# A change to a kernel

A Trainium2 kernel in Tile for eight cores. Each change is traced through the code before it is run; then its result is given, and at the end why.

## The inputs

From the reference program:

~~~python
kernel_name = 'mk_sandwich_d1_jaxref_r8_31ab17'
~~~

The reference program's inputs, by name, type and shape, before any split over the cores:

~~~text
L0_attn_x: bfloat16 [8, 256, 256]
L0_attn_w_qkv: bfloat16 [3072, 256]
L0_attn_w_o: bfloat16 [256, 2048]
L0_attn_qn_g: bfloat16 [128]
L0_attn_qn_b: bfloat16 [128]
L0_attn_kn_g: bfloat16 [128]
L0_attn_kn_b: bfloat16 [128]
L0_ffn_gate_w: bfloat16 [8, 256]
L0_ffn_w_gate: bfloat16 [8, 256, 176]
L0_ffn_w_up: bfloat16 [8, 256, 176]
L0_ffn_w_down: bfloat16 [8, 176, 256]
L0_ffn_shgate_w: bfloat16 [256]
L0_ffn_shw_gate: bfloat16 [256, 352]
L0_ffn_shw_up: bfloat16 [256, 352]
L0_ffn_shw_down: bfloat16 [352, 256]
~~~

## The kernel

This version passes the check below.

~~~python
import numpy as np
import ml_dtypes
import concourse.bass as bass
import concourse.tile as tile
from concourse import mybir
from concourse.libnrt import PhysicalAddress, get_dma_mask_from_physical, logical_to_physical_core_id
BF = mybir.dt.bfloat16
HF = mybir.dt.float16
F32 = mybir.dt.float32
I32 = mybir.dt.int32
ACT = mybir.ActivationFunctionType
OP = mybir.AluOpType
AX = mybir.AxisListType
E, HE, HS = 8, 176, 352
NEH = 14
EPS = 1e-5
MAGIC = float(0x5F3759DF - (1 << 22))
def input_shard_spec():
    return {"L0_attn_x": (("core_a", "core_b", "hbm"), None, None)}
def _constants():
    eye = np.eye(128, dtype=np.float32)
    cen = eye - 1.0 / 128
    R = np.zeros((128, 128), np.float32)
    for d in range(64):
        R[d, d + 64] = -1.0
        R[d + 64, d] = 1.0
    inv = 1.0 / (1000000.0 ** (np.arange(0, 128, 2, dtype=np.float32) / 128))
    fr = np.outer(np.arange(256, dtype=np.float32), inv)
    cos = np.concatenate([np.cos(fr), np.cos(fr)], 1).T
    sin = np.concatenate([np.sin(fr), np.sin(fr)], 1).T
    i = np.arange(128)
    mask = np.where(i[None, :] > i[:, None], -1e30, 0.0).astype(np.float32)
    ones = np.full((128, 128), 1.0 / 128, np.float32)
    pack = np.concatenate([eye, cen, R.T, R, ones, cos, sin], 1)
    packb = np.concatenate([eye, np.zeros_like(mask), mask], 1)
    sel = np.zeros((128, NEH * 128), np.float32)
    for n in range(NEH * 128):
        if n < E * HE:
            sel[n // HE, n] = 1.0
        elif n < E * HE + HS:
            sel[8, n] = 1.0
    return pack.astype(np.float16), packb.astype(ml_dtypes.bfloat16), sel.astype(ml_dtypes.bfloat16)
def _send_to_rank0(tc, cc, slots, src, sem):
    total = 0
    for arm in tc.SwitchCoreId([mybir.EngineType.Pool], n=_arms()):
        rank = arm.logical % 8
        lg0 = arm.logical - rank
        p0 = logical_to_physical_core_id(lg0, arm.node_id_4, trn_type="TRN2")
        mask = get_dma_mask_from_physical(arm.pa.phys, p0)
        pa = PhysicalAddress.from_phys(p0)
        cc.remote_dma(
            slots[:, rank], src, remote_sem=sem, pid=pa.pnc, routing_id=pa.rid, dma_engine_mask=mask
        )
        total += bin(mask).count("1")
    return total
def kernel(tc, ins, outs):
    nc = tc.nc
    x_d = ins["L0_attn_x"]
    wqkv_d = ins["L0_attn_w_qkv"]
    wo_d = ins["L0_attn_w_o"]
    out_d = outs[0]
    pack_np, packb_np, sel_np = _constants()
    pack_d = nc.inline_tensor(pack_np, name="cpack")
    packb_d = nc.inline_tensor(packb_np, name="cpackb")
    sel_d = nc.inline_tensor(sel_np, name="csel")
    with (
        tc.sbuf_pool(name="const", bufs=1) as cp,
        tc.sbuf_pool(name="work", bufs=2) as wp,
        tc.psum_pool(name="psum", bufs=1) as pp,
    ):
        nc.scalar.preload_act_table_set("natural_log_exp_and_others")
        x_sb = cp.tile([128, 2, 256], BF, name="x_sb")
        for n in range(2):
            nc.sync.dma_start(out=x_sb[:, n], in_=x_d[0, n * 128:(n + 1) * 128, :])
        packa = cp.tile([128, 256], HF, name="packa")
        nc.scalar.dma_start(out=packa[:], in_=pack_d[:, 0:256])
        ident, cen = packa[:, 0:128], packa[:, 128:256]
        packc = cp.tile([128, 896], HF, name="packc")
        RT, R, ones = (packc[:, i * 128:(i + 1) * 128] for i in range(3))
        packb = cp.tile([128, 384], BF, name="packb")
        identb, mask = packb[:, 0:128], packb[:, 128:384]
        w_nat = cp.tile([128, 20, 256], BF, name="w_nat")
        wv = wqkv_d[:, :].rearrange("(b p) h -> p b h", p=128)
        nc.sync.dma_start(out=w_nat[:, 16:20], in_=wv[:, 16:20])
        vrow = cp.tile([4, 128], BF, name="vrow")
        for i, n in enumerate(("qn_g", "qn_b", "kn_g", "kn_b")):
            nc.gpsimd.dma_start(out=vrow[i:i + 1, :], in_=ins["L0_attn_" + n][:].unsqueeze(0))
        nc.scalar.dma_start(out=packb[:], in_=packb_d[:, :])
        nc.scalar.dma_start(out=packc[:], in_=pack_d[:, 256:1152])
        nc.sync.dma_start(out=w_nat[:, 0:4], in_=wv[:, 0:4])
        w_vT = cp.tile([128, 2, 512], BF, name="w_vT")
        nc.sync.dma_start(out=w_vT[:], in_=wqkv_d[2560:3072, :], transpose=True)
        nc.sync.dma_start(out=w_nat[:, 4:8], in_=wv[:, 4:8])
        nc.sync.dma_start(out=w_nat[:, 8:16], in_=wv[:, 8:16])
        w_oT = cp.tile([128, 16, 256], BF, name="w_oT")
        nc.sync.dma_start(out=w_oT[:], in_=wo_d[:, :], transpose=True)
        gw = cp.tile([128, 256], BF, name="gw")
        nc.gpsimd.memset(gw[:], 0.0)
        nc.sync.dma_start(out=gw[0:8, :], in_=ins["L0_ffn_gate_w"][:, :])
        nc.sync.dma_start(out=gw[8:9, :], in_=ins["L0_ffn_shgate_w"][:].unsqueeze(0))
        sel = cp.tile([128, NEH * 128], BF, name="sel")
        nc.sync.dma_start(out=sel[:], in_=sel_d[:, :])
        wg = cp.tile([128, 2, NEH * 128], BF, name="wg")
        wu = cp.tile([128, 2, NEH * 128], BF, name="wu")
        wd = cp.tile([128, NEH, 256], BF, name="wd")
        for w, a, b in ((wg, "w_gate", "shw_gate"), (wu, "w_up", "shw_up")):
            nc.gpsimd.memset(w[:, :, 1760:1792], 0.0)
            for c in range(2):
                nc.sync.dma_start(
                    out=w[:, c, 0:1408].rearrange("p (e h) -> p e h", e=8),
                    in_=ins["L0_ffn_" + a][:, c * 128:(c + 1) * 128, :].rearrange("e p h -> p e h"),
                )
            nc.sync.dma_start(
                out=w[:, :, 1408:1760], in_=ins["L0_ffn_" + b][:, :].rearrange("(c p) h -> p c h", p=128)
            )
        nc.gpsimd.memset(wd[:, 13, :], 0.0)
        nc.sync.dma_start(
            out=wd[:, 0:11, :],
            in_=ins["L0_ffn_w_down"][:, :, :].rearrange("e h d -> (e h) d").rearrange("(n p) d -> p n d", p=128),
        )
        shd = ins["L0_ffn_shw_down"]
        nc.sync.dma_start(out=wd[:, 11:13, :], in_=shd[0:256, :].rearrange("(n p) d -> p n d", p=128))
        nc.sync.dma_start(out=wd[0:96, 13, :], in_=shd[256:352, :])
        cbs = []
        for n in range(2):
            cb = cp.tile([128, 128], BF, name=f"cb{n}")
            nc.gpsimd.memset(cb[:], 0.0)
            cbs.append(cb)
        def mm(shape=(128, 512), dt=F32, tag="mm", bufs=3):
            return pp.tile(list(shape), dt, tag=tag, bufs=bufs, name=tag)
        def lnconst(val, name):
            t = cp.tile([128, 1], F32, name=name)
            nc.vector.memset(t[:], val)
            return t
        eps_t = lnconst(EPS, "eps_t")
        lnD_t = lnconst(-0.5 * float(np.log(128.0)), "lnD_t")
        def ln_stats(src, tag, res):
            st = wp.tile([128, 6], F32, name=tag + "st")
            mv = wp.tile([128, 2], F32, name=tag + "mv")
            h = wp.tile([128, 1], F32, name=tag + "h")
            y = wp.tile([128, 1], F32, name=tag + "y")
            a = wp.tile([128, 1], F32, name=tag + "a")
            res += [mv[:, 0:1], y[:]]
            nc.vector.bn_stats(out=st[:], in_=src)
            yield
            nc.vector.bn_aggr(out=mv[:], in_=st[:])
            yield
            nc.vector.tensor_scalar(
                out=h[:], in0=mv[:, 1:2], scalar1=EPS, scalar2=0.5, op0=OP.add, op1=OP.mult
            )
            yield
            nc.vector.tensor_scalar(
                out=y[:].bitcast(I32), in0=h[:].bitcast(I32), scalar1=-0.5, scalar2=MAGIC, op0=OP.mult, op1=OP.add
            )
            yield
            for _ in range(2):
                nc.vector.scalar_tensor_tensor(
                    out=a[:], in0=y[:], scalar=h[:], in1=y[:], op0=OP.mult, op1=OP.mult
                )
                yield
                nc.vector.scalar_tensor_tensor(
                    out=y[:], in0=a[:], scalar=1.5, in1=y[:], op0=OP.subtract, op1=OP.mult
                )
                yield
        def normalise(out, src, res):
            nc.vector.tensor_scalar(
                out=out, in0=src, scalar1=res[0], scalar2=res[1], op0=OP.subtract, op1=OP.mult
            )
        def run(*gens):
            gens = list(gens)
            while gens:
                for g in list(gens):
                    if next(g, "end") == "end":
                        gens.remove(g)
        background = []
        def tick(k=1):
            for _ in range(k):
                while background and next(background[0], "end") == "end":
                    background.pop(0)
        xT = cp.tile([128, 2, 256], HF, name="xT")
        xn = [cp.tile([128, 256], HF, name=f"xn{n}") for n in range(2)]
        def x_norm(n):
            res = []
            yield from ln_stats(x_sb[:, n], f"x{n}", res)
            normalise(xn[n][:], x_sb[:, n], res)
            yield
        def transposed(yT, y, n, copy, tag="T"):
            ps = mm((128, 2, 128), HF, tag, 1)
            for c in range(2):
                nc.tensor.transpose(ps[:, c], y[:, c * 128:(c + 1) * 128], ident)
            copy(yT[:, :, n * 128:(n + 1) * 128], ps[:])
        wT = cp.tile([128, 2, 20 * 128], HF, name="wT")
        def prep_w(b0):
            todo = []
            for hc in range(2):
                ps = mm()
                for j in range(4):
                    nc.tensor.matmul(
                        ps[:, j * 128:(j + 1) * 128], w_nat[:, b0 + j, hc * 128:(hc + 1) * 128], cen,
                        start=True, stop=True,
                    )
                todo.append(lambda copy, hc=hc, ps=ps: copy(wT[:, hc, b0 * 128:(b0 + 4) * 128], ps[:]))
            return todo
        def project4(h0, n):
            ps = mm((128, 4, 128))
            for j in range(4):
                for hc in range(2):
                    nc.tensor.matmul(
                        ps[:, j], wT[:, hc, (h0 + j) * 128:(h0 + j + 1) * 128], xT[:, hc, n * 128:(n + 1) * 128],
                        start=hc == 0, stop=hc == 1,
                    )
            return ps
        AB = {nm: cp.tile([128, 2, 256], HF, name="AB" + nm) for nm in "qk"}
        cT = cp.tile([128, 2, 256], HF, name="cT")
        bbs = {}
        def tables():
            psv = mm((128, 4), BF, "O", 1)
            nc.tensor.transpose(psv[:], vrow[:], identb[0:4, 0:4])
            vecf = cp.tile([128, 4], F32, name="vecf")
            nc.scalar.copy(vecf[:], psv[:])
            cs = packc[:, 384:896].rearrange("p (a t) -> p a t", a=2)
            def table(out, col):
                nc.gpsimd.tensor_scalar(
                    out=out, in0=cs, scalar1=vecf[:, col:col + 1], scalar2=1.0, op0=OP.mult, op1=OP.mult
                )
            table(AB["k"][:], 2)
            for i, nm in ((1, "k"), (0, "q")):
                bbs[i] = cp.tile([128, 2, 256], HF, name="bb" + nm)
                table(bbs[i][:], 2 * i + 1)
            table(AB["q"][:], 0)
        def shifts():
            psc = mm((128, 2, 256), F32, "S", 3)
            for i in range(2):
                nc.tensor.matmul(psc[:, i], ident, bbs[i][:, 0], start=True, stop=False)
                nc.tensor.matmul(psc[:, i], RT, bbs[i][:, 1], start=False, stop=True)
            nc.scalar.copy(cT[:], psc[:])
        kO = cp.tile([128, 2, 4, 256], HF, name="kO")
        def keys(n):
            ts = slice(n * 128, (n + 1) * 128)
            ps = project4(16, n)
            sq = wp.tile([128, 4, 128], BF, name="ksq")
            rb = wp.tile([128, 4, 128], F32, name="krb")
            rbb = wp.tile([128, 4, 128], HF, name="krbb")
            kn = wp.tile([128, 4, 128], HF, name="kn")
            kt = wp.tile([128, 2, 4, 128], HF, name="kt")
            hv = [slice(0, 2), slice(2, 4)]
            for s in hv:
                nc.scalar.activation(out=sq[:, s], in_=ps[:, s], func=ACT.Square)
            yield
            pvs = []
            for s in hv:
                pv = mm((128, 2, 128), F32, "S", 3)
                nc.tensor.matmul(pv[:], ones, sq[:, s], start=True, stop=True)
                pvs.append(pv)
            for s, pv in zip(hv, pvs):
                nc.scalar.activation(out=rb[:, s], in_=pv[:], func=ACT.Ln, bias=eps_t[:])
                nc.scalar.activation(out=rbb[:, s], in_=rb[:, s], func=ACT.Exp, scale=-0.5)
            yield
            for s in hv:
                nc.vector.tensor_tensor(out=kn[:, s], in0=ps[:, s], in1=rbb[:, s], op=OP.mult)
                nc.vector.tensor_tensor(
                    out=kt[:, :, s], in0=kn[:, s].unsqueeze(1).to_broadcast([128, 2, 2, 128]),
                    in1=AB["k"][:, :, ts].unsqueeze(2).to_broadcast([128, 2, 2, 128]), op=OP.mult,
                )
            yield
            ck = cT[:, 1, ts].unsqueeze(1).to_broadcast([128, 2, 128])
            for s in hv:
                for v in range(2):
                    ps2 = mm((128, 2, 128), F32, "S", 3)
                    m1, m2 = ((ident, RT), (R, ident))[v]
                    nc.tensor.matmul(ps2[:], m1, ck, start=True, stop=False)
                    nc.tensor.matmul(ps2[:], m1, kt[:, 0, s], start=False, stop=False)
                    nc.tensor.matmul(ps2[:], m2, kt[:, 1, s], start=False, stop=True)
                    if v == 0:
                        nc.vector.tensor_copy(kO[:, v, s, ts], ps2[:])
                    else:
                        nc.scalar.copy(kO[:, v, s, ts], ps2[:])
                yield
        CK = [cp.tile([128, 4, 128 * (n + 1)], HF, name=f"CK{n}") for n in range(2)]
        def shift_scores(n, half, copies):
            g0 = 2 * half
            ps = mm((128, 2, 128 * (n + 1)), F32, "S", 3)
            for j in range(2):
                nc.tensor.matmul(
                    ps[:, j], cT[:, 0, n * 128:(n + 1) * 128], kO[:, 0, g0 + j, 0:128 * (n + 1)],
                    start=j == 0, stop=j == 1,
                )
            copies[half](CK[n][:, g0:g0 + 2], ps[:])
        V = cp.tile([128, 2, 512], HF, name="V")
        def values(n, copy):
            ps = mm((128, 512), F32, "S", 3)
            for hc in range(2):
                nc.tensor.matmul(
                    ps[:], xT[:, hc, n * 128:(n + 1) * 128], w_vT[:, hc], start=hc == 0, stop=hc == 1
                )
            copy(V[:, n], ps[:])
        attnT = cp.tile([128, 16, 256], HF, name="attnT")
        class Unit:
            def __init__(self, n, g):
                self.n, self.g = n, g
                self.ts = slice(n * 128, (n + 1) * 128)
                self.K = 128 * (n + 1)
            def q_proj(self):
                self.psQ = project4(4 * self.g, self.n)
            def q_square(self):
                self.sq = wp.tile([128, 4, 128], BF, name="qsq", bufs=3)
                nc.scalar.activation(out=self.sq[:], in_=self.psQ[:], func=ACT.Square)
            def q_rope(self, a):
                if a == 0:
                    self.t12 = wp.tile([128, 2, 4, 128], HF, name="t12", bufs=3)
                nc.vector.tensor_tensor(
                    out=self.t12[:, a], in0=self.psQ[:],
                    in1=AB["q"][:, a, self.ts].unsqueeze(1).to_broadcast([128, 4, 128]), op=OP.mult,
                )
            def q_var(self):
                self.pvar = mm((128, 4), F32, "T", 1)
                for j in range(4):
                    nc.tensor.matmul(self.pvar[:, j:j + 1], self.sq[:, j], ones[:, 0:1], start=True, stop=True)
            def q_rstd(self):
                lnv = wp.tile([128, 4], F32, name="lnv")
                nc.scalar.activation(out=lnv[:], in_=self.pvar[:], func=ACT.Ln, bias=eps_t[:])
                self.rs = wp.tile([128, 4], F32, name="qrs", bufs=3)
                nc.scalar.activation(out=self.rs[:], in_=lnv[:], func=ACT.Exp, scale=-0.5, bias=lnD_t[:])
            def q_std(self):
                sd = wp.tile([128, 4], F32, name="qsd")
                nc.vector.scalar_tensor_tensor(
                    out=sd[:], in0=self.pvar[:], scalar=EPS, in1=self.rs[:], op0=OP.add, op1=OP.mult
                )
                self.dg = wp.tile([128, 4, 128], HF, name="dg", bufs=3)
                for j in range(4):
                    nc.gpsimd.tensor_scalar(
                        out=self.dg[:, j], in0=ident, scalar1=sd[:, j:j + 1], scalar2=float(np.sqrt(128.0)),
                        op0=OP.mult, op1=OP.mult,
                    )
            def scores(self, b):
                n, g, K = self.n, self.g, self.K
                if b == 0:
                    self.per = 4 if n == 0 else 2
                    self.psS = []
                    self.mx = wp.tile([128, 4], F32, name="mx")
                    self.nb = wp.tile([128, 4], F32, name="nb")
                    self.rsum = wp.tile([128, 4], F32, name="rsum")
                    self.rinv = wp.tile([128, 4], F32, name="rinv")
                    self.P = wp.tile([128, 4, 256], HF, name="P")
                    self.Pn = wp.tile([128, 4, 256], HF, name="Pn")
                per = self.per
                psS = mm((128, per, K), F32, "S", 3)
                self.psS.append(psS)
                mbc = mask[:, 256 - K:256].unsqueeze(1).to_broadcast([128, per, K])
                nc.tensor.matmul(psS[:], identb, mbc, start=True, stop=False)
                for a in range(2):
                    for j in range(per):
                        nc.tensor.matmul(
                            psS[:, j], self.t12[:, a, b * per + j], kO[:, a, g, 0:K], start=False, stop=False
                        )
                for j in range(per):
                    nc.tensor.matmul(
                        psS[:, j], self.dg[:, b * per + j], CK[n][:, g], start=False, stop=j == per - 1
                    )
            def rowmax(self, b):
                hs = slice(b * self.per, (b + 1) * self.per)
                nc.vector.reduce_max(out=self.mx[:, hs], in_=self.psS[b][:], axis=AX.X)
                tick()
                nc.vector.scalar_tensor_tensor(
                    out=self.nb[:, hs], in0=self.mx[:, hs], scalar=-1.0, in1=self.rs[:, hs], op0=OP.mult, op1=OP.mult
                )
            def exps(self, *heads):
                for h in heads:
                    nc.scalar.activation(
                        out=self.P[:, h, 0:self.K], in_=self.psS[h // self.per][:, h % self.per], func=ACT.Exp,
                        scale=self.rs[:, h:h + 1], bias=self.nb[:, h:h + 1], accum_out=self.rsum[:, h:h + 1],
                    )
            def norm(self, *heads):
                hs = slice(heads[0], heads[-1] + 1)
                nc.vector.reciprocal(out=self.rinv[:, hs], in_=self.rsum[:, hs])
                for h in heads:
                    nc.gpsimd.tensor_scalar(
                        out=self.Pn[:, h, 0:self.K], in0=self.P[:, h, 0:self.K], scalar1=self.rinv[:, h:h + 1],
                        scalar2=1.0, op0=OP.mult, op1=OP.mult,
                    )
            def flip(self):
                n = self.n
                psT = mm((128, n + 1, 4, 128), HF, "T", 1)
                for h in range(4):
                    for jt in range(n + 1):
                        nc.tensor.transpose(psT[:, jt, h], self.Pn[:, h, jt * 128:(jt + 1) * 128], ident)
                self.PT = wp.tile([128, 2, 4, 128], HF, name="PT")
                nc.vector.tensor_copy(self.PT[:, 0:n + 1], psT[:])
            def values(self):
                n, g = self.n, self.g
                psO = mm((128, 4, 128), F32, "O", 1)
                for jt in range(n + 1):
                    nc.tensor.matmul(
                        psO[:], V[:, jt, g * 128:(g + 1) * 128], self.PT[:, jt], start=jt == 0, stop=jt == n
                    )
                nc.scalar.copy(attnT[:, 4 * g:4 * g + 4, self.ts], psO[:])
        x1 = cp.tile([128, 2, 256], F32, name="x1")
        yT = cp.tile([128, 2, 256], HF, name="yT")
        gwT = cp.tile([128, 2, 16], BF, name="gwT")
        routing = {}
        def gate_weights():
            psg = mm((128, 2, 128), BF, "T", 1)
            for c in range(2):
                nc.tensor.transpose(psg[:, c], gw[:, c * 128:(c + 1) * 128], identb)
            nc.vector.tensor_copy(gwT[:], psg[:, :, 0:16])
        def project_out(n, copy):
            ts = slice(n * 128, (n + 1) * 128)
            psA = mm((128, 256), F32, "O", 1)
            for h in range(16):
                nc.tensor.matmul(psA[:], attnT[:, h, ts], w_oT[:, h], start=h == 0, stop=h == 15)
            A = wp.tile([128, 256], F32, name="A")
            nc.scalar.copy(A[:], psA[:])
            yield
            res = []
            yield from ln_stats(A[:], "a", res)
            yy = wp.tile([128, 256], F32, name="yy")
            normalise(yy[:], A[:], res)
            yield
            nc.vector.tensor_tensor(out=x1[:, n], in0=yy[:], in1=x_sb[:, n], op=OP.add)
            yield
            res = []
            yield from ln_stats(x1[:, n], "y", res)
            y = wp.tile([128, 256], HF, name="yn")
            normalise(y[:], x1[:, n], res)
            yield
            transposed(yT, y, n, copy)
            yield
            psl = mm((128, 16), F32, "O", 1)
            for c in range(2):
                nc.tensor.matmul(psl[:], yT[:, c, ts], gwT[:, c, :], start=c == 0, stop=c == 1)
            lg = cp.tile([128, 16], F32, name=f"lg{n}")
            nc.vector.tensor_copy(lg[:], psl[:])
            yield
            m8 = cp.tile([128, 8], F32, name=f"m8{n}")
            nc.vector.max(out=m8[:], in_=lg[:, 0:8])
            yield
            hm = cp.tile([128, 1], F32, name=f"hm{n}")
            nc.vector.tensor_scalar(
                out=hm[:], in0=m8[:, 0:1], scalar1=m8[:, 1:2], scalar2=-0.5, op0=OP.add, op1=OP.mult
            )
            yield
            routing[n] = lg, m8, hm
        combT = cp.tile([128, 256], BF, name="combT")
        def route(n):
            lg, m8, hm = routing[n]
            th = wp.tile([128, 9], F32, name="th")
            nc.scalar.activation(out=th[:, 0:8], in_=lg[:, 0:8], func=ACT.Tanh, bias=hm[:])
            nc.scalar.activation(out=th[:, 8:9], in_=lg[:, 8:9], func=ACT.Tanh, scale=0.5)
            wv_ = wp.tile([128, 9], F32, name="wsel")
            nc.vector.tensor_scalar(out=wv_[:], in0=th[:], scalar1=0.5, scalar2=0.5, op0=OP.mult, op1=OP.add)
            yield
            cb = cbs[n]
            nc.vector.scalar_tensor_tensor(
                out=cb[:, 0:8], in0=lg[:, 0:8], scalar=m8[:, 1:2], in1=wv_[:, 0:8], op0=OP.is_ge, op1=OP.mult
            )
            nc.vector.tensor_copy(cb[:, 8:9], wv_[:, 8:9])
            yield
            psc_ = mm((128, 128), BF, "T", 1)
            nc.tensor.transpose(psc_[:], cb[:], identb)
            nc.vector.tensor_copy(combT[:, n * 128:(n + 1) * 128], psc_[:])
            yield
        hT = cp.tile([128, NEH, 256], BF, name="hT")
        def experts(n):
            ts = slice(n * 128, (n + 1) * 128)
            blocks = [(m0, min(4, NEH - m0)) for m0 in range(0, NEH, 4)]
            sus = []
            for m0, k in blocks:
                psG = mm((128, k, 128))
                psU = mm((128, k, 128))
                for w, ps in ((wg, psG), (wu, psU)):
                    for j in range(k):
                        cs_ = slice((m0 + j) * 128, (m0 + j + 1) * 128)
                        for c in range(2):
                            nc.tensor.matmul(ps[:, j], w[:, c, cs_], yT[:, c, ts], start=c == 0, stop=c == 1)
                sg = wp.tile([128, 4, 128], BF, name="sg")
                nc.scalar.activation(out=sg[:, 0:k], in_=psG[:], func=ACT.Silu)
                su = wp.tile([128, 4, 128], BF, name="su", bufs=8)
                nc.vector.tensor_tensor(out=su[:, 0:k], in0=psU[:], in1=sg[:, 0:k], op=OP.mult)
                sus.append(su)
                yield
            eng = nc.gpsimd if n == 0 else nc.vector
            for (m0, k), su in zip(blocks, sus):
                psC = mm((128, k, 128), F32, "S", 3)
                for j in range(k):
                    cs_ = slice((m0 + j) * 128, (m0 + j + 1) * 128)
                    nc.tensor.matmul(psC[:, j], sel[:, cs_], combT[:, ts], start=True, stop=True)
                cw = wp.tile([128, 4, 128], BF, name="cw", bufs=4)
                nc.scalar.copy(cw[:, 0:k], psC[:])
                eng.tensor_tensor(out=hT[:, m0:m0 + k, ts], in0=cw[:, 0:k], in1=su[:, 0:k], op=OP.mult)
                yield
        o_sb = [cp.tile([128, 256], BF, name=f"o_sb{n}") for n in range(2)]
        def finish(n):
            ts = slice(n * 128, (n + 1) * 128)
            psD = mm((128, 256), F32, "O", 1)
            for m in range(NEH):
                nc.tensor.matmul(psD[:], hT[:, m, ts], wd[:, m], start=m == 0, stop=m == NEH - 1)
            res = []
            yield from ln_stats(psD[:], "d", res)
            yy = wp.tile([128, 256], F32, name="yy")
            normalise(yy[:], psD[:], res)
            yield
            nc.vector.tensor_tensor(out=o_sb[n][:], in0=yy[:], in1=x1[:, n], op=OP.add)
            yield
        every = [cp.tile([128, 8, 256], BF, name=f"every{n}") for n in range(2)]
        sc, ve = nc.scalar.copy, nc.vector.tensor_copy
        ordered = {mybir.EngineType.PE, mybir.EngineType.Activation, mybir.EngineType.DVE, mybir.EngineType.Pool}
        with tc.manual_schedule(engines=ordered):
            wk = prep_w(16)
            wk[0](sc), wk[1](sc)
            tables()
            run(x_norm(0), x_norm(1))
            transposed(xT, xn[0], 0, ve, "T")
            transposed(xT, xn[1], 1, ve, "O")
            units = [Unit(n, g) for n in range(2) for g in range(4)]
            u0, u1 = units[0], units[1]
            k0 = keys(0)
            next(k0)
            w0 = prep_w(0)
            w0[0](ve), w0[1](ve)
            next(k0)
            shifts()
            next(k0)
            u0.q_proj()
            w1 = prep_w(4)
            u0.q_square()
            u0.q_rope(0)
            next(k0)
            u0.q_var()
            u0.q_rstd()
            u0.q_std()
            u0.q_rope(1)
            next(k0)
            w1[0](sc), w1[1](ve)
            shift_scores(0, 0, (ve, ve))
            k1 = keys(1)
            def step(i):
                A, B, C, D = (units[j] if 0 <= j < 8 else None for j in (i + 2, i + 1, i, i - 1))
                if A:
                    A.q_proj()
                    A.q_rope(0)
                    tick()
                    A.q_rope(1)
                    tick()
                if D:
                    D.flip()
                    tick()
                if C:
                    C.exps(0, 1, 2)
                if A:
                    A.q_square()
                if C:
                    C.exps(3)
                    C.norm(0, 1)
                    tick()
                if B:
                    for b in range(1 if B.n == 0 else 2):
                        B.scores(b)
                if C:
                    C.norm(2, 3)
                    tick()
                if A:
                    A.q_var()
                    A.q_rstd()
                if B:
                    B.rowmax(0)
                    tick()
                if A:
                    A.q_std()
                    tick()
                if B and B.n:
                    B.rowmax(1)
                    tick()
                if D:
                    D.values()
            step(-1)
            values(0, sc)
            w2 = prep_w(8)
            w2[0](sc), w2[1](ve)
            shift_scores(0, 1, (ve, ve))
            step(0)
            w3 = prep_w(12)
            w3[0](sc), w3[1](ve)
            next(k1), next(k1)
            step(1)
            next(k1), next(k1), next(k1)
            step(2)
            shift_scores(1, 0, (sc, sc))
            shift_scores(1, 1, (sc, sc))
            values(1, sc)
            gate_weights()
            step(3)
            step(4)
            for e in every:
                nc.gpsimd.memset(e[:, 0, 0:1], 0.0)
            background.append(project_out(0, ve))
            step(5)
            step(6)
            step(7)
            u = units[7]
            while background:
                tick()
            e0 = experts(0)
            next(e0)
            u.flip()
            u.values()
            next(e0)
            po = project_out(1, sc)
            next(po)
            r0 = route(0)
            filler = [e0, e0, r0, r0, r0, e0, e0, e0, e0]
            for j, _ in enumerate(po):
                if j % 2 and filler:
                    next(filler.pop(0))
            for f in filler:
                next(f)
            run(route(1), finish(0), experts(1))
            run(finish(1))
        with tc.collective(
            replica_groups=[list(range(8))], shared_outs=[e[:] for e in every], sems=2
        ) as cc:
            tot = []
            for n in range(2):
                cc.remote_dma_broadcast_einops(
                    every[n][:], o_sb[n][:], remote_sem=cc.sems[n], repeat="R p f -> S p R f"
                )
            for n in range(2):
                cc.wait_inc(cc.sems[n], 16, acquire=[every[n][:]])
        for n in range(2):
            nc.sync.dma_start(
                out=out_d[:, n * 128:(n + 1) * 128, :].rearrange("r p h -> p r h"), in_=every[n][:]
            )
~~~

## The check

Each version is built for the chip and then run in the instruction-level simulator with its race detector on. The run must end, and the outputs must be finite and agree with the reference within bounds. A version can fail by a data race, a semaphore race, a deadlock, NaN or inf, wrong values, a read of memory that it has not written, or a refusal by the build. The simulator fills memory that was never written with NaN and refuses most reads of bytes that still belong to an earlier tile. Tile gives a tile its slot at its first write; tiles of one tag take their slots in the order in which the code first writes them, while other ready work may be reordered; a deadlock over slots is found when the kernel is built.

## Change 1, to the kernel above

~~~diff
--- before.py
+++ after.py
@@ -405,9 +405,12 @@
             nc.vector.tensor_copy(gwT[:], psg[:, :, 0:16])
         def project_out(n, copy):
             ts = slice(n * 128, (n + 1) * 128)
-            psA = mm((128, 256), F32, "O", 1)
+            psA = mm((128, 256))
             for h in range(16):
                 nc.tensor.matmul(psA[:], attnT[:, h, ts], w_oT[:, h], start=h == 0, stop=h == 15)
+                if h == 11:
+                    yield
+            yield
             A = wp.tile([128, 256], F32, name="A")
             nc.scalar.copy(A[:], psA[:])
             yield
@@ -460,11 +463,11 @@
             nc.vector.tensor_copy(combT[:, n * 128:(n + 1) * 128], psc_[:])
             yield
         hT = cp.tile([128, NEH, 256], BF, name="hT")
-        def experts(n):
+        blocks = [(m0, min(4, NEH - m0)) for m0 in range(0, NEH, 4)]
+        sus = {}
+        def gate_up(n):
             ts = slice(n * 128, (n + 1) * 128)
-            blocks = [(m0, min(4, NEH - m0)) for m0 in range(0, NEH, 4)]
-            sus = []
-            for m0, k in blocks:
+            for bi, (m0, k) in enumerate(blocks):
                 psG = mm((128, k, 128))
                 psU = mm((128, k, 128))
                 for w, ps in ((wg, psG), (wu, psU)):
@@ -472,21 +475,24 @@
                         cs_ = slice((m0 + j) * 128, (m0 + j + 1) * 128)
                         for c in range(2):
                             nc.tensor.matmul(ps[:, j], w[:, c, cs_], yT[:, c, ts], start=c == 0, stop=c == 1)
+                yield
                 sg = wp.tile([128, 4, 128], BF, name="sg")
                 nc.scalar.activation(out=sg[:, 0:k], in_=psG[:], func=ACT.Silu)
                 su = wp.tile([128, 4, 128], BF, name="su", bufs=8)
                 nc.vector.tensor_tensor(out=su[:, 0:k], in0=psU[:], in1=sg[:, 0:k], op=OP.mult)
-                sus.append(su)
+                sus[n, bi] = su
                 yield
-            eng = nc.gpsimd if n == 0 else nc.vector
-            for (m0, k), su in zip(blocks, sus):
+        def combine(n, eng):
+            ts = slice(n * 128, (n + 1) * 128)
+            for bi, (m0, k) in enumerate(blocks):
                 psC = mm((128, k, 128), F32, "S", 3)
                 for j in range(k):
                     cs_ = slice((m0 + j) * 128, (m0 + j + 1) * 128)
                     nc.tensor.matmul(psC[:, j], sel[:, cs_], combT[:, ts], start=True, stop=True)
                 cw = wp.tile([128, 4, 128], BF, name="cw", bufs=4)
                 nc.scalar.copy(cw[:, 0:k], psC[:])
-                eng.tensor_tensor(out=hT[:, m0:m0 + k, ts], in0=cw[:, 0:k], in1=su[:, 0:k], op=OP.mult)
+                yield
+                eng.tensor_tensor(out=hT[:, m0:m0 + k, ts], in0=cw[:, 0:k], in1=sus[n, bi][:, 0:k], op=OP.mult)
                 yield
         o_sb = [cp.tile([128, 256], BF, name=f"o_sb{n}") for n in range(2)]
         def finish(n):
@@ -494,8 +500,9 @@
             psD = mm((128, 256), F32, "O", 1)
             for m in range(NEH):
                 nc.tensor.matmul(psD[:], hT[:, m, ts], wd[:, m], start=m == 0, stop=m == NEH - 1)
+            yield
             res = []
-            yield from ln_stats(psD[:], "d", res)
+            yield from ln_stats(psD[:], f"d{n}", res)
             yy = wp.tile([128, 256], F32, name="yy")
             normalise(yy[:], psD[:], res)
             yield
@@ -530,11 +537,30 @@
             u0.q_std()
             u0.q_rope(1)
             next(k0)
-            w1[0](sc), w1[1](ve)
+            w1[0](sc), w1[1](sc)
             shift_scores(0, 0, (ve, ve))
+            u0.scores(0)
+            u0.rowmax(0)
+            u1.q_proj()
+            u1.q_rope(0)
+            u1.q_rope(1)
+            u0.exps(0, 1)
+            u1.q_square()
+            u0.exps(2, 3)
+            u1.q_var()
+            u1.q_rstd()
+            u0.norm(0, 1)
+            u0.norm(2, 3)
+            u1.q_std()
+            values(0, sc)
+            w2 = prep_w(8)
+            w2[0](sc), w2[1](ve)
+            shift_scores(0, 1, (ve, ve))
             k1 = keys(1)
-            def step(i):
+            def step(i, start=None, mid=None, end=None):
                 A, B, C, D = (units[j] if 0 <= j < 8 else None for j in (i + 2, i + 1, i, i - 1))
+                if start:
+                    start()
                 if A:
                     A.q_proj()
                     A.q_rope(0)
@@ -544,18 +570,20 @@
                 if D:
                     D.flip()
                     tick()
-                if C:
+                if i:
                     C.exps(0, 1, 2)
                 if A:
                     A.q_square()
-                if C:
+                if i:
                     C.exps(3)
                     C.norm(0, 1)
                     tick()
+                if mid:
+                    mid()
                 if B:
                     for b in range(1 if B.n == 0 else 2):
                         B.scores(b)
-                if C:
+                if i:
                     C.norm(2, 3)
                     tick()
                 if A:
@@ -572,48 +600,67 @@
                     tick()
                 if D:
                     D.values()
-            step(-1)
-            values(0, sc)
-            w2 = prep_w(8)
-            w2[0](sc), w2[1](ve)
-            shift_scores(0, 1, (ve, ve))
-            step(0)
-            w3 = prep_w(12)
-            w3[0](sc), w3[1](ve)
-            next(k1), next(k1)
-            step(1)
-            next(k1), next(k1), next(k1)
-            step(2)
-            shift_scores(1, 0, (sc, sc))
-            shift_scores(1, 1, (sc, sc))
-            values(1, sc)
-            gate_weights()
+                if end:
+                    end()
+            def after0():
+                w3 = prep_w(12)
+                w3[0](sc), w3[1](ve)
+                next(k1)
+            def in2():
+                next(k1), next(k1)
+            def after2():
+                shift_scores(1, 0, (sc, sc))
+                shift_scores(1, 1, (sc, sc))
+                values(1, sc)
+                gate_weights()
+            step(0, end=after0)
+            step(1, mid=lambda: next(k1), end=lambda: next(k1))
+            step(2, mid=in2, end=after2)
             step(3)
             step(4)
             for e in every:
                 nc.gpsimd.memset(e[:, 0, 0:1], 0.0)
-            background.append(project_out(0, ve))
-            step(5)
+            po = project_out(0, ve)
+            step(5, start=lambda: (next(po), next(po)), end=lambda: (next(po), background.append(po)))
             step(6)
+            po1 = project_out(1, sc)
+            g0 = gate_up(0)
             step(7)
-            u = units[7]
             while background:
                 tick()
-            e0 = experts(0)
-            next(e0)
-            u.flip()
-            u.values()
-            next(e0)
-            po = project_out(1, sc)
-            next(po)
+            next(po1)
+            units[7].flip()
+            next(g0)
             r0 = route(0)
-            filler = [e0, e0, r0, r0, r0, e0, e0, e0, e0]
-            for j, _ in enumerate(po):
-                if j % 2 and filler:
-                    next(filler.pop(0))
-            for f in filler:
-                next(f)
-            run(route(1), finish(0), experts(1))
+            next(r0)
+            next(g0)
+            units[7].values()
+            next(r0), next(r0)
+            c0 = combine(0, nc.gpsimd)
+            next(g0)
+            next(po1)
+            next(po1)
+            next(c0)
+            next(g0)
+            next(c0)
+            next(c0)
+            rest = [g0, g0, c0, c0, c0, g0, g0, c0, c0]
+            for j, _ in enumerate(po1):
+                if j % 2 and rest:
+                    next(rest.pop(0))
+            for r in rest:
+                next(r)
+            f0 = finish(0)
+            next(f0)
+            g1 = gate_up(1)
+            r1 = route(1)
+            next(g1)
+            next(r1), next(r1)
+            next(g1), next(g1)
+            next(r1)
+            next(g1)
+            c1 = combine(1, nc.vector)
+            run(g1, f0, c1)
             run(finish(1))
         with tc.collective(
             replica_groups=[list(range(8))], shared_outs=[e[:] for e in every], sems=2
~~~

### Trace

1. Diff in order.
 - `project_out`: psA moves from tag "O" (1 slot) to "mm" (3), with yields after head 11 and after head 15.
 - `experts` splits into `gate_up` (mm; `sg`, `su`) and `combine` (S; `cw`, `hT`), linked by dict `sus[n, bi]`, with more yields.
 - `finish`: a yield after the matmuls; stats tags become d0/d1.
 - Prologue: `step(-1)` is unrolled, u0's exps and norm move up, `w1[1]` copies on ScalarE.
 - `step`: hooks start/mid/end, and `if i:` replaces `if C:`.
 - Hooks place k1, w3, the shift scores, values(1) and the gate weights.
 - Tail: new order of po1, g0, r0, c0, f0, g1, r1, c1.

2. Prologue, who writes before who reads. keys yields five times: squares, variance, kn/kt, kO half 0, kO half 1. Five `next(k0)` precede `shift_scores(0, 0, ...)`, so kO[n=0] is complete and CK[0][:,0:2] is written before `u0.scores(0)`. u0's t12 (both ropes) and dg (`q_std`) are also earlier. `u1.q_proj` reads wT heads 4-7, written by the w1 copies just above. u2 in step 0 needs heads 8-11: w2 is copied before it. u3 in step 1 needs 12-15: `after0` copies w3 at the end of step 0. All sources come first.

3. Are u0's exps done twice or lost? `if i:` is false only at 0, where C is u0; its exps and norms stand in the prologue. For i=1..7, C is always a unit. u1.scores runs in step 0 as B and needs CK[0][:,1], written by `shift_scores(0, 0)`. u2.scores in step 1 needs CK[0][:,2], from `shift_scores(0, 1)` in the prologue. Each unit is handled once.

4. k1: call 1 in after0, 2 in step 1 mid, 3 in step 1 end, 4 and 5 in step 2 mid. CK[1] and V[:,1] come in after2, ahead of step 3, where u4 first scores with K=256. u4's flip and values with n=1 come in step 5. The count of five matches.

5. Prologue mm slots: k0's ps, two w0 tiles, u0.psQ, two w1 tiles. When w1 is first written, k0's ps has its last reader in the third `next(k0)`, and the w0 copies are earlier. u1.psQ follows the w1 copies. In after0, two w3 tiles and then k1's ps come after u2's square. k1's ps stays live until step 1's end; u3.psQ takes another slot and is freed by u3's square, and u4.psQ finds room. No cycle.

6. T slot: u0.pvar's last reader is `u0.q_std()`, before `u1.q_var()`; u1.pvar's is `u1.q_std()`, before step 0's q_var. S slots: u0.psS is read by the exps before values(0) is written. In step 1 the two pv tiles follow u1's exps in code. In step 2 the four ps2 tiles each have their copy next to them. After2 writes three S tiles while u3.psS is held, cycling through the two other slots, since each copy precedes the next need. The passing code does that same four-tile run with u3.psS pending: with strict rotation values(1) would need u3.psS's slot and hang there, so slots come from whatever is free. That matters in step 9.

7. po in step 5: start issues heads 0-11, then 12-15; u3.values ran in step 4 as D, so attnT n=0 is complete. psA holds one mm slot across step 5 while u7.psQ takes another. End copies A, then po joins background. Could its "T" transpose fall between u7.pvar's write and `q_std`? po is appended only after step 5, the last step with an A. From step 6 each T tile's copy stands beside its transposes, and the same goes for psl and psO on O. Closed.

8. `next(po1)` after step 7 reads attnT n=1 heads 0-11, groups 0-2, from u4, u5 and u6; u6.values ran in step 7. Heads 12-15 come with the second `next(po1)`, after `units[7].values()`. psA's accumulation group stays open across other matmuls. By the Trainium skill (PSUM), a starting matmul clears bits only in its own bank and quadrants; psA has its own bank, so its partial sum survives.

9. mm in the tail: psA, psG0 and psU0 fill all three slots. The second `next(g0)` issues Silu and the product, the last readers of psG0 and psU0, depending on nothing later. The third `next(g0)` writes psG1 and psU1 into those two freed slots while psA is held. Would rotation put psG1 on psA's slot, with heads 12-15 behind it on TensorE? That would be a cycle, but step 6 shows a free slot is taken. Heads 12-15 then run, and the third `next(po1)` copies psA out.

10. r0: three calls finish combT n=0 before the first `next(c0)`; routing[0] is set when `while background` exhausts po. g0 has 8 yields: 4 used, 4 in rest. c0 has 8: 3 used, 5 in rest. Order in rest: g0's calls 5-6 make sus[0,2] before c0's call 6 reads it; calls 7-8 make sus[0,3] before c0's call 8. No StopIteration. po1 has 23 yields left after its third call (8+1+1+8+1+1+1+1+1), giving 11 odd trips, so all nine entries run. Exhausting po1 sets routing[1] and yT n=1 before r1 and g1.

11. f0's first call reads hT n=0, complete after c0's eighth call. psD holds the one O slot until normalise. Inside that window r1 uses T, g1 mm, c1 S; nothing else takes O. finish(1) starts after run has exhausted f0. In run(g1, f0, c1), g1's call 6 makes sus[1,2] before c1's call 6, and call 8 makes sus[1,3] before c1's eighth. r1's third call wrote combT n=1 earlier.

12. su has 8 slots for 8 tiles; cw's 4 recycle, each read one call later. SBUF grows only by a few tiny stats tiles. PSUM is still 3+3+1+1 = 8 banks. GpSimd's product reads cw and su, both in SBUF, so the PSUM ban is respected. The copies from PSUM are on ScalarE or VectorE.

13. Weighing: no order cycle, missing producer or wrong index was found. The riskiest new access is psG1/psU1 while psA is half accumulated; the product line reading psU0 in the second `next(g0)`, with free-slot allocation, closes it. The forecast is a pass.

Verdict before the run: it passes the check (chance of passing: 88 in 100).

### Result

The version passed the check.

## Why change 1 passed

A near version read memory that it had not written, or went out of bounds:

~~~text
concourse.bass_interp.WorkerFailure: Worker process crashed during simulation: 1 (exit code 1), 2 (exit code 1), 3 (exit code 1), 4 (exit code 1), 5 (exit code 1), 6 (exit code 1), 7 (exit code 1), 8 (exit code 1)
Worker 1 raised RuntimeError: Attempt to read data for sbuf tensor attnT_167 (id: 34) accessed memory that's uninitialized
(The other workers' errors are in this exception's `raised`, and on stderr.)
~~~

From that version to this one:

~~~diff
--- before.py
+++ after.py
@@ -625,9 +625,9 @@
             step(6)
             po1 = project_out(1, sc)
-            next(po1)
             g0 = gate_up(0)
             step(7)
             while background:
                 tick()
+            next(po1)
             units[7].flip()
             next(g0)
~~~

The tightest place is where `project_out(1, sc)` first reads `attnT`. Its first `next(po1)` runs heads 0 to 11 on token block 1, that is groups 0 to 2, written by `values()` of `units[4]`, `units[5]` and `units[6]`. In `step(i)` the unit D is `units[i - 1]`, so `units[6]` reaches `D.values()` only inside `step(7)`. This version calls `next(po1)` after `step(7)` and after `while background:`, so all twelve heads have been copied into `attnT`. Heads 12 to 15 come with the second `next(po1)`, which follows `units[7].values()`.

The near version differs only in placing `next(po1)` before `step(7)`. Heads 8 to 11 were then read before `units[6].values()` had been traced, so no earlier writer existed to wait for. The message names a read of uninitialized `attnT_167`; it does not name the heads, but by the code those four are the only ones of the twelve without a writer yet, since `units[4].values()` and `units[5].values()` were traced in `step(5)` and `step(6)`.

The rule comes from the code and the message: Tile orders a read after writers already traced, and the simulator refuses a plain matmul's read of bytes never written. The split `psA` is also safe: it owns its bank, and `psG` and `psU` of the next block can take the two slots freed by the Silu activation and the `su` product.

On a chip. No chip run of this version is shown, and a pass in the simulator leaves that open.

The trace in hindsight. The forecast was right. Step 8 decided it: it places `u6.values` in `step(7)`, ahead of the first `next(po1)`, which is the point where the near version broke.

Step 6 is loosely worded where it says "that same four-tile run with u3.psS pending": the four tiles are `u3.psS` itself and the three S tiles written after it, two from `shift_scores` and one from `values(1, sc)`. Read so, the count is right, and under strict rotation over three slots `values(1, sc)` would land on the slot of `u3.psS`, as the step says. 

Step 9 leans on step 6's inference that a freed slot is taken in any order; the build passing settles that `psG1` did not have to wait for `psA`. Step 13 ranks that slot question as the riskiest access, while the near run shows the `attnT` order of step 8 was at least as exposed. The counts of `k0`, `k1`, `g0`, `c0` and `po1` recount correctly.

To carry over. When an accumulation over heads is split into generator calls and started early, check for each call which heads it reads and in which step the last writer of those heads is traced.
